# A change to a kernel

A Trainium2 kernel in raw Bass. Each change is traced through the code before it is run; then its result is given, and at the end why.

## The inputs

From the reference program:

~~~python
kernel_name = 'mk_adaln_attn_ffn_d1_seqx_r4_e42df1'
~~~

The reference program's inputs, by name, type and shape:

~~~text
x: float32 [32, 64, 1024]
itok_B_0_15: int32 [32]
itok_B_1_14: int32 [32]
L0_cond_weights: float32 [16, 64, 64]
L0_attn_Wq: float32 [1024, 1024]
L0_attn_Wk: float32 [1024, 1024]
L0_attn_Wv: float32 [1024, 1024]
L0_attn_Wo: float32 [1024, 1024]
L0_cond2_weight: float32 [16, 1024, 1024]
L0_ffn_gate_w: float32 [1025, 3]
L0_ffn_gate_b: float32 [3]
L0_ffn_w1: float32 [3, 1024, 1024]
L0_ffn_b1: float32 [3, 1024]
L0_ffn_w2: float32 [3, 1024, 1024]
L0_ffn_b2: float32 [3, 1024]
~~~

## The kernel

This version passes the check below. Parts that the changes do not touch are left out, as marked.

~~~python
from contextlib import ExitStack
import numpy as np
import concourse.bass as bass
from concourse import mybir
F32 = mybir.dt.float32
F32R = mybir.dt.float32r
I32 = mybir.dt.int32
ALU = mybir.AluOpType
ACT = mybir.ActivationFunctionType
AX = mybir.AxisListType
P = 128
B, T, D = 32, 64, 1024
HEADS, DH = 16, 64
NE = 3
BT = 512
BB = BT // T
NBLK = B * T // BT
NC = D // P
NP = BT // P
# ... lines 20 to 37 stand in the diff
USE_IT = tuple(u + NF // 2 + NC // 2 for u in USE_SLABS)
R_SHIFT, R_PICK, R_COEF, R_STEPS = 9, 21, 33, 44
SPAN0 = 4
C_ID, C_TWO, C_SEL, C_MASK, C_ROT, C_ONE, C_EIGHT, C_FROM, C_TO = 0, 128, 192, 320, 448, 512, 516, 520, 528
C_END = C_TO + BB
def shape_constants():
# ... lines 44 to 52 left out
    plus, minus = np.cos(angle) + np.sin(angle), np.cos(angle) - np.sin(angle)
    c[:, C_ROT:C_ROT + T] = np.concatenate([plus, minus, plus, minus])
    c[:, C_ONE] = 1.0
    c[:, C_EIGHT:C_EIGHT + 4] = tok[:, None] % 4 == np.arange(4)[None, :]
    c[:, C_FROM:C_FROM + BB] = BB - np.arange(BB)
# ... lines 58 to 64 stand in the diff
        snap = (lambda v: v) if fixed else eng.snap
        self.i, self.last = i, last
        self.pos = snap(i * POS_ALL + POS_IT)
        self.fills = [snap(i * FILLS + FILLS0[s]) for s in (0, 3)]
        self.use = [snap(i * USE_IT[j] + USE0[j]) for j in range(2)]
        self.batch = snap(i * BB)
        self.slab = snap(i * NC + NC)
        self.act = snap(i * (NE * NC))
        self.f0 = POS_FLAST if last else POS_F
        self.fuse = (0, 0) if last else USE_SLABS
    def filled(self, off):
        return self.fills[off % RING == 3] + (off // RING + 1)
def build(nc, x_pairs, x_cols, ids_mix, ids_adapter, mix_w, wq, wk, wv, wo, adapter_w, gate_w,
          gate_last, gate_b, w1, b1, w2, b2, consts, out):
    ctx = ExitStack()
    with ctx:
        def sb(name, shape, dt=F32):
            return ctx.enter_context(nc.sbuf_tensor(name, shape, dt))
        def sem(name):
            return ctx.enter_context(nc.semaphore(name))
# ... lines 85 to 90 stand in the diff
        ot_hi = sb("ot_hi", [P, NC, BT], F32R)
        ot_lo = sb("ot_lo", [P, NC, BT], F32R)
        yy = sb("yy", [P, NC, BB, 2, T], F32R)
        xT = sb("xT", [P, NC, BT])
        scratch = sb("scratch", [P, 4 * D])
        x_nat = scratch[:, :].rearrange("p (n d) -> p n d", n=NP)
# ... lines 97 to 104 left out
        mix = qk_land[:, 1].rearrange("p c h u i -> p (c h u i)")[:, 0:NP * P].rearrange("p (n k) -> p n k", n=NP)
# ... lines 106 to 126 left out
        idm = sb("idm", [1, B], I32)
        ida = sb("ida", [1, B], I32)
# ... lines 129 to 146 left out
        banks = ctx.enter_context(nc.psum_tensor("banks", [P, 8, 512], F32))
        GB = [0, 1]
# ... lines 149 to 155 stand in the diff
            return banks[:, pair[0]:pair[1] + 1, :].rearrange("p a (n h t) -> p (a n) h t", n=2, h=2)
# ... lines 157 to 166 stand in the diff
        w_lo = sem("w_lo")
        x_hi, x_lo = sem("x_hi"), sem("x_lo")
        mixw_hi, mixw_lo = sem("mixw_hi"), sem("mixw_lo")
        gwr_hi, gwr_lo = sem("gwr_hi"), sem("gwr_lo")
        mixed = sem("mixed")
        h_hi, h_lo = sem("h_hi"), sem("h_lo")
        gemm_done = sem("gemm_done")
        drained = [sem("drained0"), sem("drained1")]
# ... lines 175 to 180 left out
        pv_done, o_hi, o_lo = sem("pv_done"), sem("o_hi"), sem("o_lo")
        x1_hi, x1_lo = sem("x1_hi"), sem("x1_lo")
        y_copied, abs_summed = sem("y_copied"), sem("abs_summed")
        yt_done, y_hi, y_lo = sem("yt_done"), sem("y_hi"), sem("y_lo")
        lt_done, lt_copied = sem("lt_done"), sem("lt_copied")
        router_mm, router_exp, picked_mm = sem("router_mm"), sem("router_exp"), sem("picked_mm")
        r_step = sem("r_step")
        coef_ready, coef_spread = sem("coef_ready"), sem("coef_spread")
        spans_ready = sem("spans_ready")
        act_scaled, act_hi, act_lo = sem("act_scaled"), sem("act_hi"), sem("act_lo")
        bias_added = sem("bias_added")
        out_stored = [sem("out_stored0"), sem("out_stored1")]
# ... lines 193 to 198 stand in the diff
            first = eng.value_load(spans[0:1, 0, bass.ds(e, 1)], min_val=0, max_val=BB - SPAN0)
            size = eng.value_load(spans[0:1, 1, bass.ds(e, 1)], min_val=SPAN0, max_val=BB)
# ... lines 201 to 205 left out
        def _(sp):
            def fill(pos, s, src):
                sp.wait_ge(w_hi, pos + 1)
                sp.wait_ge(w_lo, pos + 1)
                sp.dma_start(raw[:, s, :], src).then_inc(raw_ready[s], 16)
# ... lines 211 to 230 stand in the diff
            sp.dma_start(gw_last[:, :], gate_last.to_broadcast((P, NE))).then_inc(const_landed, 16)
            sp.dma_start(gb[:, :], gate_b.to_broadcast((P, NE))).then_inc(const_landed, 16)
            sp.dma_start(b1_t[:, :, :], b1).then_inc(const_landed, 16)
            sp.dma_start(b2_t[:, :, :], b2).then_inc(const_landed, 16)
            with sp.Fori(0, NC) as m:
                for j in range(2):
                    sp.wait_ge(w_hi, m * SLAB0 + (j + 1))
                    if j == 1:
# ... lines 239 to 252 stand in the diff
                k = Counts(sp, i, last)
                if not last:
# ... lines 255 to 271 stand in the diff
                            for s in range(RING):
                                fill(k.pos + (g * RING + (k.f0 + (e * 2 + j) * NC + s)), s,
                                     w[g * RING + (e * NC + s), :, :])
                if not last:
                    with sp.If(i < NBLK - 2):
                        sp.wait_ge(act_lo, k.act + NE * NC)
# ... lines 278 to 291 stand in the diff
                even, odd = qk_land[:, j, :, :, 0, :], qk_land[:, j, :, :, 1, :]
                pool.wait_ge(qk_landed[j], slab * 16 + 16)
                pool.wait_ge(w_hi, pos + 1)
# ... lines 295 to 318 left out
            def iteration(i, last):
                k = Counts(pool, i, last)
# ... lines 321 to 327 stand in the diff
                    softmax(k.slab + (NC - 1))
                    zero_mix()
                for n in range(NC):
                    use = k.fuse[n % 2] + NF // 2 - NC // 2 + n // 2
                    done = k.use[n % 2] + (use + 2)
                    if not last:
                        done = pool.snap(done)
# ... lines 335 to 347 left out
        def _(pe):
# ... lines 349 to 352 left out
            def wait_piece(pos):
                pe.wait_ge(w_hi, pos + (1 + RING))
                pe.wait_ge(w_lo, pos + (1 + RING))
# ... lines 356 to 361 left out
            def chunks(s, bank, src, cs, ready=None, span=(0, BB)):
# ... lines 363 to 365 left out
                for c in cs:
                    if ready is not None:
                        ready_hi, ready_lo, base = ready
                        pe.wait_ge(ready_hi, base + (c + 1))
                        pe.wait_ge(ready_lo, base + (c + 1))
                    w = slice(c * P, c * P + P)
                    hi, lo = moving(src, c, span)
                    mm = three(dst, w_hi_t[:, s, w], w_lo_t[:, s, w], hi, lo, c == 0, c == NC - 1)
                return mm
            def gemm(pos, s, bank, use, src, ready=None, n=1, span=(0, BB)):
# ... lines 376 to 387 stand in the diff
                    for p in range(NP):
                        w = slice(p * P, p * P + P)
                        mm = three(banks[:, MB[c % 4], w], ha_hi[:, c, w], ha_lo[:, c, w],
                                   mix_hi[:, p, :], mix_lo[:, p, :], True, True)
                    mm.then_inc(mixed, 1)
            def turn_probs(slab):
                pe.wait_ge(sm_probs, slab + 1)
                pe.wait_ge(v_hi, slab + 1)
                pe.wait_ge(v_lo, slab + 1)
                for h in range(2):
                    for p in range(NP):
                        mm = pe.transpose(banks[:, TB[h], p * P:p * P + P], probs[:, h, p, :], ident)
                    mm.then_inc(pt_done, 1)
            def outputs(slab, pair):
# ... lines 402 to 409 left out
            def turn_values(copied):
                pe.wait_ge(drained[0], copied)
                for p in range(NP):
                    w = slice(p * P, p * P + P)
                    mm = pe.transpose(banks[:, TB[0], w], vT[:, w], ident)
                mm.then_inc(vt_done, 1)
            def scores(slab):
                pe.wait_ge(qk_hi, slab * 2 + 2)
                pe.wait_ge(qk_lo, slab * 2 + 2)
                for p in range(NP):
                    for h in range(2):
                        w, r = slice(p * P, p * P + P), slice(h * DH, h * DH + DH)
# ... lines 422 to 443 stand in the diff
                    wait_turned(k, b - 1)
                for c in range(NC):
                    mm = pe.matmul(banks[:, TB[1], c * T:c * T + T], y_nat[:, c * P:c * P + P],
                                   cst[:, C_TWO:C_TWO + T], start=True, stop=True)
                mm.then_inc(yt_done, 1)
            def wait_turned(k, b):
# ... lines 450 to 457 stand in the diff
                gemm(pos, 0, 0, m * 2, "ha", (h_hi, h_lo, 0) if first else None)
                gemm(pos + 1, 1, 1, m, "ha")
                if not first:
                    turn_probs(m - 1)
                gemm(pos + 2, 2, 0, m * 2 + 1, "ha", n=2)
                if not first:
# ... lines 464 to 469 stand in the diff
            pe.wait_ge(gwr_lo, 1)
            plain_slab(0, True)
            with pe.Fori(1, NC) as m:
                plain_slab(m, False)
            for n in range(2):
                wait_piece(POS_O0 + n)
                pe.wait_ge(drained[n], USE_SLABS[n] + 1)
                chunks(n, GB[n], "ot", range(NC - 1), (o_hi, o_lo, 0) if n == 0 else None)
            turn_probs(NC - 1)
# ... lines 479 to 513 stand in the diff
            def expert_piece(k, f, g, ready=None, span=(0, BB)):
                src = "ha" if f // NC % 2 else "yy"
                gemm(k.pos + (g * RING + (k.f0 + f)), f % RING, f % 2,
                     k.use[f % 2] + (g * 2 + (k.fuse[f % 2] + f // 2)), src, ready, 1, span)
# ... lines 518 to 523 stand in the diff
                for c in range(NC):
                    for u in range(2):
                        mm = pe.matmul(dst, gw_two[:, c, :], yy[:, c, :, u, :],
                                       start=(c == 0 and u == 0), stop=(c == NC - 1 and u == 1))
                mm.then_inc(lt_done, 1)
                expert_piece(k, 0, 0)
                pe.wait_ge(abs_summed, k.batch + BB)
# ... lines 531 to 575 left out
                    for_span(pe, k, e, pieces)
# ... lines 577 to 595 stand in the diff
        @block.scalar
        def _(act):
            def copy(dst, src):
                return act.activation(dst, src, ACT.Copy)
            def split(pos, s, filled, n=1):
                act.wait_ge(raw_ready[s], filled * 16)
                if not (isinstance(pos, int) and pos < RING):
# ... lines 603 to 616 stand in the diff
                act.wait_ge(drained[j], rotated)
                copy(qk_hi_t[:, j, :], rot[:, j, :]).then_inc(qk_hi, 1)
            def exp(slab):
                act.wait_ge(sm_shift, slab + 1)
                act.activation(probs, probs, ACT.Exp).then_inc(sm_exp, 1)
            def probs_hi(slab):
                for h in range(2):
                    act.wait_ge(pt_done, slab * 2 + (h + 1))
                    copy(pt_hi_t[:, h, :], banks[:, TB[h], :]).then_inc(pt_hi, 1)
            def copy_values(done):
                act.wait_ge(gemm_done, done)
                copy(vT, banks[:, GB[0], :]).then_inc(drained[0], 1)
            def values_hi(slab):
                act.wait_ge(vt_done, slab + 1)
                copy(v_hi_t[:, :, :].rearrange("p n k -> p (n k)"), banks[:, TB[0], :]).then_inc(v_hi, 1)
            def out_hi(slab, m, pair):
                act.wait_ge(pv_done, slab + 1)
                for h in range(2):
                    r = slice(h * DH, h * DH + DH)
                    ins = copy(ot_hi[r, m, :].rearrange("p (n t) -> p n t", n=NP), o_banks(pair)[r, :, h, :])
                ins.then_inc(o_hi, 1)
# ... lines 638 to 646 stand in the diff
                yt = banks[:, TB[1], :].rearrange("p (c t) -> p c t", c=NC)
                copy(yy[:, :, b, 0, :], yt).then_inc(y_hi, 1)
                for u, t in enumerate((slice(VISION, T), slice(0, VISION))):
                    ins = act.activation(junk[:, :, t], yt[:, :, t], ACT.Abs, accum_out=abs_sum_t[:, u, b:b + 1])
                ins.then_inc(abs_summed, 1)
            act.sem_inc(w_hi, RING)
            def plain_slab(m, first):
# ... lines 654 to 662 left out
                if not first:
                    out_hi(m - 1, m - 1, YB)
# ... lines 665 to 673 stand in the diff
            plain_slab(0, True)
# ... lines 675 to 693 stand in the diff
                    split(k.pos + (g * RING + off), off % RING, k.filled(off) + g)
                def activate(e, f, g, func):
                    act.wait_ge(gemm_done, k.pos + (g * RING + (k.f0 + f + 1)))
                    act.activation(act_t[:, f % 2, :], banks[:, GB[f % 2], :], func,
                                   bias=b1_t[:, e, bass.ds(g * RING + f % NC, 1)])\
                        .then_inc(drained[f % 2], 1)
                def scaled_hi(e, m, g):
# ... lines 701 to 707 stand in the diff
                act.wait_ge(lt_done, k.i + 1)
                copy(l_two[:, :], banks[0:8, YB[0], :]).then_inc(lt_copied, 1)
# ... lines 710 to 742 left out
            def iteration(i, last):
                k = Counts(act, i, last)
# ... lines 745 to 768 stand in the diff
                            rotated_hi(slab, 0, k.use[0] + (2 * m + 2))
                        elif piece == "k":
                            ahead(off)
                            rotated_hi(slab, 1, k.use[1] + (m + 2))
# ... lines 773 to 801 stand in the diff
        @block.vector
        def _(dve):
            def minus(dst, src, hi):
                return dve.tensor_tensor(dst, src, hi.bitcast(F32), ALU.subtract)
            def lo_piece(pos, s, n=1):
                dve.wait_ge(w_hi, pos + (1 + RING))
                minus(w_lo_t[:, s, :], raw[:, s, :], w_hi_t[:, s, :]).then_inc(w_lo, n)
# ... lines 809 to 812 left out
            def split_x(blk):
                for p in range(NP):
                    w = slice(p * P, p * P + P)
                    dve.wait_ge(x_hi, blk * NP + (p + 1))
                    minus(ha_lo[:, :, w], x_nat[:, p, :].rearrange("p (c d) -> p c d", c=NC),
# ... lines 818 to 825 stand in the diff
                dve.wait_ge(gemm_done, done)
                dve.tensor_tensor(rot[:, j, :].rearrange("p (b t) -> p b t", b=BB),
                                  banks[:, GB[j], :].rearrange("p (b t) -> p b t", b=BB), rot_f, ALU.mult)\
                    .then_inc(drained[j], 1)
            def rotated_lo(slab, j, rotated):
                dve.wait_ge(qk_hi, slab * 2 + (j + 1))
                dve.wait_ge(drained[j], rotated)
                minus(qk_lo_t[:, j, :], rot[:, j, :], qk_hi_t[:, j, :]).then_inc(qk_lo, 1)
# ... lines 834 to 842 left out
            def softmax_sum(slab):
                dve.wait_ge(sm_exp, slab + 1)
                dve.tensor_reduce(row_sum[:, :], pr, AX.X, ALU.add).then_inc(sm_sum, 1)
                dve.wait_ge(sm_sum, slab + 1)
                dve.reciprocal(row_inv[:, :], row_sum[:, :]).then_inc(sm_inv, 1)
            def probs_lo(slab):
                for h in range(2):
                    dve.wait_ge(pt_hi, slab * 2 + (h + 1))
                    minus(pt_lo_t[:, h, :], banks[:, TB[h], :], pt_hi_t[:, h, :]).then_inc(pt_lo, 1)
            def values_lo(slab):
                dve.wait_ge(v_hi, slab + 1)
                minus(v_lo_t[:, :, :].rearrange("p n k -> p (n k)"), banks[:, TB[0], :],
                      v_hi_t[:, :, :].rearrange("p n k -> p (n k)")).then_inc(v_lo, 1)
            def out_lo(slab, m, pair):
                dve.wait_ge(o_hi, slab + 1)
                for h in range(2):
                    r = slice(h * DH, h * DH + DH)
                    ins = minus(ot_lo[r, m, :].rearrange("p (n t) -> p n t", n=NP), o_banks(pair)[r, :, h, :],
                                ot_hi[r, m, :].rearrange("p (n t) -> p n t", n=NP))
                ins.then_inc(o_lo, 1)
            def turned_y(k, b):
                dve.wait_ge(y_hi, k.batch + (b + 1))
                dve.wait_ge(abs_summed, k.batch + (b + 1))
                minus(yy[:, :, b, 1, :], banks[:, TB[1], :].rearrange("p (c t) -> p c t", c=NC),
                      yy[:, :, b, 0, :]).then_inc(y_lo, 1)
# ... lines 868 to 953 left out
            def plain_slab(m, first):
# ... lines 955 to 966 left out
                lo_piece(m * SLAB0 + (SLAB0 + 1), 1)
# ... lines 968 to 976 stand in the diff
            plain_slab(0, True)
            with dve.Fori(1, NC) as m:
                plain_slab(m, False)
            softmax_sum(NC - 1)
# ... lines 981 to 1001 stand in the diff
                    lo_piece(k.pos + (g * RING + off), off % RING)
                def scale(e, f, g=0):
                    if e * NC + f % NC > 1:
                        dve.wait_ge(act_lo, k.act + (g * RING + (e * NC + f % NC - 1)))
                    dve.wait_ge(drained[f % 2], k.use[f % 2] + (g * 2 + (k.fuse[f % 2] + f // 2 + 2)))
# ... lines 1007 to 1071 left out
            def iteration(i, last):
                k = Counts(dve, i, last)
# ... lines 1074 to 1091 stand in the diff
                                softmax_sum(slab - 1)
                            rotate(0, k.pos + (off + 1))
                            rotated_lo(slab, 0, k.use[0] + (2 * m + 2))
                        elif piece == "k":
                            rotate(1, k.pos + (off + 1))
# ... lines 1097 to 1119 stand in the diff
def kernel(**inputs):
    import concourse.bacc as _bacc
# ... lines 1122 to 1156 left out
~~~

## The check

Each version is built for the chip and then run in the instruction-level simulator with its race detector on. The run must end, and the outputs must be finite and agree with the reference within bounds. A version can fail by a data race, a semaphore race, a deadlock, NaN or inf, wrong values, a read of memory that it has not written, or a refusal by the build. The simulator fills memory that was never written with NaN and refuses most reads of bytes that still belong to an earlier tile.

## Change 1, to the kernel above

~~~diff
--- before.py
+++ after.py
@@ -20,18 +20,25 @@
 RING = 4
 GC = 8
 VISION = int(T * 0.3)
+WARM = 13
 WOVEN = ["q", 0, 1, "k", 2, 3, "v", 4, 5, 6, 7]
 NW = len(WOVEN)
-LAST = ["q", 0, 1, "k", 2, 3, 4, 5, 6, 7, "v"]
+NWOVEN = 6
+PLAIN = ["q", "k", "v"]
+FIRST = BB - NWOVEN
+WO = [("o", 0), ("o", 1)]
+for _c in range(NC):
+    WO += [(b, _c) for b in range(FIRST)] + ([("o", _c + 2)] if _c + 2 < NC else [])
+NWO = len(WO)
 SLAB0 = RING
 POS_O0 = NC * SLAB0
-POS_IT = POS_O0 + NC
+POS_IT = POS_O0 + NWO
 NF = NE * 2 * NC
-POS_F = NC * NW
-POS_FLAST = BB * NC
+POS_F = NWOVEN * NW + (NC - NWOVEN) * len(PLAIN)
+POS_FLAST = NWOVEN * NC
 POS_O = POS_F + NF
-POS_ALL = POS_O + NC
-FILLS0 = (NC + NC // RING,) * 3 + (NC // RING,)
+POS_ALL = POS_O + NWO
+FILLS0 = (NC + NWO // RING,) * 3 + (NWO // RING,)
 FILLS = POS_ALL // RING
 USE_SLABS = (2 * NC, NC)
 USE0 = tuple(u + NC // 2 for u in USE_SLABS)
@@ -58,7 +65,9 @@
     c[:, C_TO:C_TO + BB] = 1 + np.arange(BB)
     return c
 def order(m):
-    return WOVEN if m < NC - 1 else LAST
+    return WOVEN if m < NWOVEN else PLAIN
+def slab_pos(m):
+    return min(m, NWOVEN) * NW + max(m - NWOVEN, 0) * len(PLAIN)
 class Counts:
     def __init__(self, eng, i, last):
         fixed = isinstance(i, int)
@@ -85,6 +94,7 @@
         raw = sb("raw", [P, RING, D])
         w_hi_t = sb("w_hi_t", [P, RING, D], F32R)
         w_lo_t = sb("w_lo_t", [P, RING, D], F32R)
+        warm = raw[:, RING - 1, 0:BT]
         qk_land = sb("qk_land", [P, 2, NC, 2, 2, 32])
         ha_hi = sb("ha_hi", [P, NC, BT], F32R)
         ha_lo = sb("ha_lo", [P, NC, BT], F32R)
@@ -149,7 +159,7 @@
         YB = [2, 3]
         TB = [4, 5]
         SB = [6, 7]
-        MB = TB + SB
+        MB = GB + [TB[0], YB[1]]
         CB = [SB[0], SB[1], YB[0]]
         ident = cst[:, C_ID:C_ID + P]
         def o_banks(pair):
@@ -157,10 +167,11 @@
         const_landed = sem("const_landed")
         ids_landed = sem("ids_landed")
         mix_zeroed = sem("mix_zeroed")
+        warm_zeroed = sem("warm_zeroed")
         gw_zeroed = sem("gw_zeroed")
         raw_ready = [sem(f"raw_ready{s}") for s in range(RING)]
         qk_landed = [sem("q_landed"), sem("k_landed")]
-        x_landed = sem("x_landed")
+        x_landed = [sem("x_landed0"), sem("x_landed1")]
         mix_landed = sem("mix_landed")
         xT_landed = [sem("xT_landed0"), sem("xT_landed1")]
         w_hi = sem("w_hi")
@@ -193,6 +204,15 @@
         block = ctx.enter_context(nc.Block())
         N_CONST = 7
         HC = NC // 2
+        def load_mix(eng, blk, zeroed):
+            eng.wait_ge(mix_zeroed, zeroed)
+            for b in range(BB):
+                a = eng.value_load(idm[0:1, bass.ds(blk * BB + b, 1)], min_val=0, max_val=15)
+                h = b % 2
+                eng.dma_start(mix[h * T:h * T + T, b // 2, h * T:h * T + T], mix_w[a, :, :])\
+                   .then_inc(mix_landed, 16)
+        def out_banks(m):
+            return YB if m >= NWOVEN else SB
         def adapter_banks(k, b):
             return ((YB, SB)[b % 2], 2) if k.last else (YB, 1)
         def for_span(eng, k, e, body):
@@ -211,20 +231,17 @@
             def land(m, js=(0, 1)):
                 for j, w in [(j, (wq, wk)[j]) for j in js]:
                     sp.dma_start(qk_land[:, j], w[m, :, :]).then_inc(qk_landed[j], 16)
-            def load_mix(blk, zeroed):
-                sp.wait_ge(mix_zeroed, zeroed)
-                for b in range(BB):
-                    a = sp.value_load(idm[0:1, bass.ds(blk * BB + b, 1)], min_val=0, max_val=15)
-                    h = b % 2
-                    sp.dma_start(mix[h * T:h * T + T, b // 2, h * T:h * T + T], mix_w[a, :, :])\
-                      .then_inc(mix_landed, 16)
+            def load_tokens(blk):
+                for h in range(2):
+                    p = slice(h * NP // 2, (h + 1) * NP // 2)
+                    sp.dma_start(x_nat[:, p, :], x_pairs[blk, :, p, :]).then_inc(x_landed[h], 16)
             def load_x(blk, zeroed):
-                sp.dma_start(x_nat, x_pairs[blk, :, :, :]).then_inc(x_landed, 16)
-                load_mix(blk, zeroed)
+                load_tokens(blk)
+                load_mix(sp, blk, zeroed)
             sp.dma_start(idm[:, :], ids_mix).then_inc(ids_landed, 16)
-            sp.dma_start(x_nat, x_pairs[0, :, :, :]).then_inc(x_landed, 16)
+            load_tokens(0)
             sp.wait_ge(ids_landed, 16)
-            load_mix(0, 1)
+            load_mix(sp, 0, 1)
             sp.dma_start(ida[:, :], ids_adapter).then_inc(const_landed, 16)
             sp.dma_start(cst[:, :], consts).then_inc(const_landed, 16)
             sp.dma_start(gw[:, :, :], gate_w).then_inc(const_landed, 16)
@@ -239,14 +256,18 @@
                         sp.wait_ge(mixw_lo, 1)
                     land(m, (j,))
                 fill(m * SLAB0 + 2, 2, wv[m, :, :])
-            for n in range(6):
-                fill(POS_O0 + n, n % RING, wo[n, :, :])
+            def fill_wo(pos0, js, blk):
+                ids = [sp.value_load(ida[0:1, bass.ds(blk * BB + b, 1)], min_val=0, max_val=15)
+                       for b in range(FIRST)]
+                for j in js:
+                    b, c = WO[j]
+                    fill(pos0 + j, j % RING, wo[c, :, :] if b == "o" else adapter_w[ids[b] * NC + c, :, :])
+            sp.wait_ge(const_landed, 16 * N_CONST)
+            fill_wo(POS_O0, range(6), 0)
             sp.wait_ge(pt_done, 2 * NC)
             sp.wait_ge(vt_done, NC)
             load_x(1, 2)
-            for n in range(6, NC):
-                fill(POS_O0 + n, n % RING, wo[n, :, :])
-            sp.wait_ge(const_landed, 16 * N_CONST)
+            fill_wo(POS_O0, range(6, NWO), 0)
             def iteration(i, last):
                 if not last:
                     mixw = sp.snap(i + 2)
@@ -255,17 +276,26 @@
                     land(0, (0,))
                     sp.wait_ge(mixw_lo, mixw)
                     land(0, (1,))
-                for b in range(BB):
-                    a = sp.value_load(ida[0:1, bass.ds(i * BB + b, 1)], min_val=0, max_val=15)
-                    for w, piece in enumerate(range(NC) if last else order(b)):
-                        off = b * (NC if last else NW) + w
-                        if piece == "v":
-                            fill(k.pos + off, off % RING, wv[b, :, :])
-                            if b < NC - 1:
-                                sp.wait_ge(w_hi, k.pos + (b * NW + WOVEN.index("k") + 1 + RING))
-                                land(b + 1)
-                        elif isinstance(piece, int):
-                            fill(k.pos + off, off % RING, adapter_w[a * NC + piece, :, :])
+                def adapters(b):
+                    return sp.value_load(ida[0:1, bass.ds(i * BB + b, 1)], min_val=0, max_val=15) * NC
+                if last:
+                    for b in range(FIRST, BB):
+                        a = adapters(b)
+                        for c in range(NC):
+                            off = (b - FIRST) * NC + c
+                            fill(k.pos + off, off % RING, adapter_w[a + c, :, :])
+                else:
+                    for m in range(NC):
+                        a = adapters(m + FIRST) if m < NWOVEN else None
+                        for w, piece in enumerate(order(m)):
+                            off = slab_pos(m) + w
+                            if piece == "v":
+                                fill(k.pos + off, off % RING, wv[m, :, :])
+                                if m < NC - 1:
+                                    sp.wait_ge(w_hi, k.pos + (slab_pos(m) + order(m).index("k") + 1 + RING))
+                                    land(m + 1)
+                            elif isinstance(piece, int):
+                                fill(k.pos + off, off % RING, adapter_w[a + piece, :, :])
                 for e in range(NE):
                     for j, w in enumerate((w1, w2)):
                         with sp.Fori(0, NC // RING) as g:
@@ -278,14 +308,14 @@
                         blk = nc.s_assert_within(i + 2, 2, NBLK - 1, skip_runtime_bounds_check_because=
                                                  "the branch is taken only where i + 2 is a block")
                         load_x(blk, i + 3)
-                    for n in range(NC):
-                        fill(k.pos + (POS_O + n), n % RING, wo[n, :, :])
+                    fill_wo(k.pos + POS_O, range(NWO), i + 1)
             with sp.Fori(0, NBLK - 1) as i:
                 iteration(i, False)
             iteration(NBLK - 1, True)
         @block.gpsimd
         def _(pool):
             pool.memset(mix, 0.0).then_inc(mix_zeroed, 1)
+            pool.memset(warm, 0.0).then_inc(warm_zeroed, 1)
             pool.memset(gw_two[:, :, :].bitcast(F32), 0.0).then_inc(gw_zeroed, 1)
             def take(j, slab, pos, s):
                 r = raw[:, s, :].rearrange("p (c h u i) -> p c h u i", c=NC, h=2, u=2)
@@ -321,7 +351,7 @@
                 if not last:
                     for m in range(NC):
                         for j, what in enumerate("qk"):
-                            off = m * NW + order(m).index(what)
+                            off = slab_pos(m) + order(m).index(what)
                             take(j, k.slab + m, k.pos + off, off % RING)
                         if m > 0:
                             softmax(k.slab + (m - 1))
@@ -376,12 +406,12 @@
                 wait_piece(pos)
                 pe.wait_ge(drained[bank], use + 1)
                 chunks(s, GB[bank], src, range(NC), ready, span).then_inc(gemm_done, n)
-            def mix_tokens(blk):
+            def mix_tokens(blk, cs=range(NC)):
                 pe.wait_ge(mixw_hi, blk + 1)
                 pe.wait_ge(mixw_lo, blk + 1)
                 pe.wait_ge(x_hi, blk * NP + NP)
                 pe.wait_ge(x_lo, blk * NP + NP)
-                for c in range(NC):
+                for c in cs:
                     if c >= len(MB):
                         pe.wait_ge(h_hi, blk * NC + (c - 3))
                         pe.wait_ge(h_lo, blk * NC + (c - 3))
@@ -422,22 +452,23 @@
                         mm = three(banks[:, SB[h], w], qk_hi_t[r, 0, w], qk_lo_t[r, 0, w],
                                    qk_hi_t[r, 1, w], qk_lo_t[r, 1, w], True, True)
                 mm.then_inc(score_done, 1)
-            def adapter_piece(k, b, c, off):
-                wait_piece(k.pos + off)
+            def adapter_piece(pos, s, batch, b, c, pair):
+                wait_piece(pos)
                 if b == 0:
-                    pe.wait_ge(x1_hi, k.batch + (c + 1))
-                    pe.wait_ge(x1_lo, k.batch + (c + 1))
-                pair, lag = adapter_banks(k, b)
-                if c == 0 and b >= lag:
-                    pe.wait_ge(y_copied, k.batch + (b - lag + 1))
+                    pe.wait_ge(x1_hi, batch + (c + 1))
+                    pe.wait_ge(x1_lo, batch + (c + 1))
                 still = yy[:, c, b, :, :].rearrange("p u t -> p (u t)")
                 for half in range(2):
                     w = slice(half * 512, half * 512 + 512)
-                    pe.matmul(banks[:, pair[half], :], still, w_hi_t[:, off % RING, w],
-                              start=(c == 0), stop=False)
-                    mm = pe.matmul(banks[:, pair[half], :], still, w_lo_t[:, off % RING, w],
+                    pe.matmul(banks[:, pair[half], :], still, w_hi_t[:, s, w], start=(c == 0), stop=False)
+                    mm = pe.matmul(banks[:, pair[half], :], still, w_lo_t[:, s, w],
                                    start=False, stop=(c == NC - 1))
                 mm.then_inc(gemm_done, 1)
+            def next_adapter(k, b, c, off):
+                pair, lag = adapter_banks(k, b)
+                if c == 0:
+                    pe.wait_ge(y_copied, k.batch + (b - lag + 1))
+                adapter_piece(k.pos + off, off % RING, k.batch, b, c, pair)
             def turn_y(k, b):
                 pe.wait_ge(y_copied, k.batch + (b + 1))
                 if b > 0:
@@ -450,8 +481,13 @@
                 pe.wait_ge(y_hi, k.batch + (b + 1))
                 pe.wait_ge(y_lo, k.batch + (b + 1))
                 pe.wait_ge(abs_summed, k.batch + (b + 1))
-            def project(pos0, use, n, ready=None):
-                gemm(pos0 + n, n % RING, n % 2, use[n % 2] + n // 2, "ot", ready)
+            def project(pos0, use, batch, js):
+                for j in js:
+                    b, c = WO[j]
+                    if b == "o":
+                        gemm(pos0 + j, j % RING, c % 2, use[c % 2] + c // 2, "ot")
+                    else:
+                        adapter_piece(pos0 + j, j % RING, batch, b, c, (YB, SB)[b])
             ones = cst[:, C_ONE:C_ONE + 1].to_broadcast((P, P))
             def plain_slab(m, first):
                 pos = m * SLAB0
@@ -464,6 +500,9 @@
                     outputs(m - 1, YB)
                 turn_values(m * 2 + 3)
                 scores(m)
+            pe.wait_ge(warm_zeroed, 1)
+            for _ in range(WARM):
+                pe.matmul(banks[:, GB[0], :], warm[:, 0:P], warm, start=True, stop=True)
             mix_tokens(0)
             pe.wait_ge(const_landed, 16 * N_CONST)
             pe.wait_ge(gwr_hi, 1)
@@ -479,35 +518,36 @@
             outputs(NC - 1, YB)
             for n in range(2):
                 chunks(n, GB[n], "ot", [NC - 1], (o_hi, o_lo, 0)).then_inc(gemm_done, 1)
-            for n in range(2, NC):
-                project(POS_O0, USE_SLABS, n)
+            project(POS_O0, USE_SLABS, 0, range(2, NWO))
             def woven_slab(k, m):
                 slab = k.slab + m
                 for w, piece in enumerate(order(m)):
-                    off = m * NW + w
+                    off = slab_pos(m) + w
                     if piece == "q":
                         gemm(k.pos + off, off % RING, 0, k.use[0] + 2 * m, "ha",
                              (h_hi, h_lo, k.batch + NC) if m == 0 else None)
                     elif piece == "k":
                         gemm(k.pos + off, off % RING, 1, k.use[1] + m, "ha")
                         if m > 0:
-                            if m > 1:
-                                wait_turned(k, m - 2)
+                            wait_turned(k, min(m, BB - 1))
                             turn_probs(slab - 1)
                     elif piece == "v":
                         gemm(k.pos + off, off % RING, 0, k.use[0] + (2 * m + 1), "ha")
+                        if m == NWOVEN:
+                            pe.wait_ge(y_copied, k.batch + BB)
                         if m > 0:
-                            outputs(slab - 1, SB)
-                        if m == NC - 1:
-                            turn_y(k, m)
+                            outputs(slab - 1, out_banks(m))
+                        if m == NWOVEN:
+                            turn_y(k, BB - 1)
+                        if m >= NWOVEN:
                             turn_values(k.use[0] + (2 * m + 3))
                     else:
-                        adapter_piece(k, m, piece, off)
-                        if piece == 4 and m < NC - 1:
+                        next_adapter(k, m + FIRST, piece, off)
+                        if piece == 4:
                             turn_values(k.use[0] + (2 * m + 3))
                         if piece == 5 and m > 0:
-                            turn_y(k, m - 1)
-                if m > 0:
+                            turn_y(k, m + FIRST - 1)
+                if 0 < m < NWOVEN:
                     pe.wait_ge(o_hi, slab)
                     pe.wait_ge(o_lo, slab)
                 scores(slab)
@@ -518,6 +558,9 @@
             def experts(k):
                 if k.last:
                     turn_y(k, BB - 1)
+                else:
+                    pe.wait_ge(o_hi, k.slab + (NC - 1))
+                    pe.wait_ge(o_lo, k.slab + (NC - 1))
                 pe.wait_ge(y_hi, k.batch + BB)
                 pe.wait_ge(y_lo, k.batch + BB)
                 dst = banks[0:GC, YB[0], :].rearrange("p (b t) -> p b t", b=BB)
@@ -577,19 +620,24 @@
             def iteration(i, last):
                 k = Counts(pe, i, last)
                 if last:
-                    for b in range(BB):
+                    turn_y(k, 0)
+                    for b in range(FIRST, BB):
                         for c in range(NC):
-                            adapter_piece(k, b, c, b * NC + c)
-                            if c == 3 and b > 0:
+                            next_adapter(k, b, c, (b - FIRST) * NC + c)
+                            if c == 3:
                                 turn_y(k, b - 1)
                     experts(k)
                     return
-                mix_tokens(i + 1)
+                mix_tokens(i + 1, range(4))
+                turn_y(k, 0)
+                mix_tokens(i + 1, (4, 5))
+                turn_y(k, 1)
+                mix_tokens(i + 1, (6, 7))
                 for m in range(NC):
                     woven_slab(k, m)
                 experts(k)
-                for n in range(NC):
-                    project(k.pos + POS_O, [k.use[j] + (USE_SLABS[j] + NF // 2) for j in range(2)], n)
+                project(k.pos + POS_O, [k.use[j] + (USE_SLABS[j] + NF // 2) for j in range(2)], k.slab,
+                        range(NWO))
             with pe.Fori(0, NBLK - 1) as i:
                 iteration(i, False)
             iteration(NBLK - 1, True)
@@ -603,14 +651,14 @@
                     act.wait_ge(gemm_done, pos - (RING - 1))
                 copy(w_hi_t[:, s, :], raw[:, s, :]).then_inc(w_hi, n)
             def split_x(blk):
-                act.wait_ge(x_landed, blk * 16 + 16)
                 for p in range(NP):
+                    act.wait_ge(x_landed[p // (NP // 2)], blk * 16 + 16)
                     copy(ha_hi[:, :, p * P:p * P + P], x_nat[:, p, :].rearrange("p (c d) -> p c d", c=NC))\
                         .then_inc(x_hi, 1)
                 act.wait_ge(mix_landed, blk * (16 * BB) + 16 * BB)
                 copy(mix_hi[:, :, :], mix).then_inc(mixw_hi, 1)
-            def mixed_hi(blk):
-                for c in range(NC):
+            def mixed_hi(blk, cs=range(NC)):
+                for c in cs:
                     act.wait_ge(mixed, blk * NC + (c + 1))
                     copy(ha_hi[:, c, :], banks[:, MB[c % 4], :]).then_inc(h_hi, 1)
             def rotated_hi(slab, j, rotated):
@@ -638,9 +686,8 @@
             def x1_piece(batch, n, added):
                 act.wait_ge(drained[n % 2], added)
                 copy(yy[:, n, :, 0, :], xT[:, n, :].rearrange("p (b t) -> p b t", b=BB)).then_inc(x1_hi, 1)
-            def copy_y(k, b, done):
+            def copy_y(b, done, pair):
                 act.wait_ge(gemm_done, done)
-                pair, _ = adapter_banks(k, b)
                 copy(y_nat, banks[:, pair[0]:pair[0] + 2, :].rearrange("p a n -> p (a n)")).then_inc(y_copied, 1)
             def turned_y(k, b):
                 act.wait_ge(yt_done, k.batch + (b + 1))
@@ -665,9 +712,11 @@
                 split(m * SLAB0 + (SLAB0 + 1), 1, m + 2)
                 values_hi(m)
             split_x(0)
+            mixed_hi(0, range(NC - 2))
             split(0, 0, 1)
+            mixed_hi(0, [NC - 2])
             split(1, 1, 1)
-            mixed_hi(0)
+            mixed_hi(0, [NC - 1])
             act.wait_ge(const_landed, 16 * N_CONST)
             act.wait_ge(gw_zeroed, 1)
             copy(gw_two[:, :, 0:NE], gw[:, :, :]).then_inc(gwr_hi, 1)
@@ -675,19 +724,20 @@
             with act.Fori(1, NC) as m:
                 plain_slab(m, False)
             exp(NC - 1)
-            split(POS_O0 + 2, 2, FILLS0[2] - 1)
+            k0 = Counts(act, 0, False)
+            split(POS_O0 + 2, 2, k0.filled(2 - NWO))
             probs_hi(NC - 1)
             out_hi(NC - 1, NC - 1, YB)
-            k0 = Counts(act, 0, False)
-            def project_piece(pos, filled, n, batch, use):
-                split(pos, (n + 3) % RING, filled)
-                x1_piece(batch, n, use[n % 2] + (n // 2 + 2))
-            for n in range(NC):
-                off = n + 3 - NC
-                filled = k0.filled(off) if off >= 0 else FILLS0[(n + 3) % RING] - (1 if off < -RING else 0)
-                project_piece(POS_IT + off, filled, n, 0, USE_SLABS)
-                if n == 3:
-                    split_x(1)
+            def project(k, off0, batch, use, split_next):
+                for j, (b, n) in enumerate(WO):
+                    if j == NWO - 1:
+                        copy_y(0, k.pos + (off0 + j), YB)
+                    split(k.pos + (off0 + j + 3), (j + 3) % RING, k.filled(off0 + j + 3))
+                    if b == "o":
+                        x1_piece(batch, n, use[n % 2] + (n // 2 + 2))
+                        if n == 3:
+                            split_next()
+            project(k0, -NWO, 0, USE_SLABS, lambda: split_x(1))
             def experts(k):
                 def split_ahead(f, g=0):
                     off = k.f0 + f + 3
@@ -701,7 +751,7 @@
                     act.wait_ge(act_scaled, k.act + (g * RING + (e * NC + m + 1)))
                     copy(ha_hi[:, g * RING + m, :], scaled_t[:, m % 2, :]).then_inc(act_hi, 1)
                 if k.last:
-                    copy_y(k, BB - 1, k.pos + k.f0)
+                    copy_y(BB - 1, k.pos + k.f0, SB)
                     turned_y(k, BB - 1)
                 else:
                     exp(k.slab + (NC - 1))
@@ -745,24 +795,31 @@
                 def ahead(off):
                     split(k.pos + (off + 3), (off + 3) % RING, k.filled(off + 3))
                 if last:
-                    for b in range(BB):
+                    turned_y(k, 0)
+                    copy_y(1, k.pos, SB)
+                    for b in range(FIRST, BB):
                         for c in range(NC):
-                            ahead(b * NC + c) if c or not b else None
-                            if c == 0 and b > 0:
-                                copy_y(k, b - 1, k.pos + b * NC)
-                                ahead(b * NC + c)
-                            if c == 4 and b > 0:
+                            off = (b - FIRST) * NC + c
+                            if c == 0 and b > FIRST:
+                                copy_y(b - 1, k.pos + off, adapter_banks(k, b - 1)[0])
+                            ahead(off)
+                            if c == 4:
                                 turned_y(k, b - 1)
                     experts(k)
                     return
-                mixed_hi(i + 1)
+                mixed_hi(i + 1, range(4))
+                turned_y(k, 0)
+                copy_y(1, k.pos, SB)
+                mixed_hi(i + 1, (4, 5))
+                turned_y(k, 1)
+                mixed_hi(i + 1, (6, 7))
                 for m in range(NC):
                     slab = k.slab + m
                     for w, piece in enumerate(order(m)):
-                        off = m * NW + w
+                        off = slab_pos(m) + w
                         if piece == "q":
-                            if m > 0:
-                                copy_y(k, m - 1, k.pos + off)
+                            if 0 < m <= NWOVEN:
+                                copy_y(m + FIRST - 1, k.pos + off, YB)
                             ahead(off)
                             if m > 0:
                                 exp(slab - 1)
@@ -773,29 +830,25 @@
                             if m > 0:
                                 probs_hi(slab - 1)
                         elif piece == "v":
-                            if m == NC - 1:
-                                copy_y(k, m, k.pos + off)
                             ahead(off)
                             copy_values(k.pos + (off + 1))
                             if m > 0:
-                                out_hi(slab - 1, m - 1, SB)
-                            if m == NC - 1:
-                                turned_y(k, m)
+                                out_hi(slab - 1, m - 1, out_banks(m))
+                            if m == NWOVEN:
+                                turned_y(k, BB - 1)
+                            if m >= NWOVEN:
                                 values_hi(slab)
                         else:
                             ahead(off)
-                            if piece == 4 and m < NC - 1:
+                            if piece == 4:
                                 values_hi(slab)
                             if piece == 6 and m > 0:
-                                turned_y(k, m - 1)
+                                turned_y(k, m + FIRST - 1)
                 experts(k)
-                for n in range(NC):
-                    off = POS_O + n + 3
-                    project_piece(k.pos + off, k.filled(off), n, k.slab,
-                                  [k.use[j] + (USE_SLABS[j] + NF // 2) for j in range(2)])
-                    if n == 3:
-                        with act.If(i < NBLK - 2):
-                            split_x(i + 2)
+                def split_next():
+                    with act.If(i < NBLK - 2):
+                        split_x(i + 2)
+                project(k, POS_O, k.slab, [k.use[j] + (USE_SLABS[j] + NF // 2) for j in range(2)], split_next)
             with act.Fori(0, NBLK - 1) as i:
                 iteration(i, False)
             iteration(NBLK - 1, True)
@@ -818,8 +871,8 @@
                           ha_hi[:, :, w]).then_inc(x_lo, 1)
                 dve.wait_ge(mixw_hi, blk + 1)
                 minus(mix_lo[:, :, :], mix, mix_hi[:, :, :]).then_inc(mixw_lo, 1)
-            def mixed_lo(blk):
-                for c in range(NC):
+            def mixed_lo(blk, cs=range(NC)):
+                for c in cs:
                     dve.wait_ge(h_hi, blk * NC + (c + 1))
                     minus(ha_lo[:, c, :], banks[:, MB[c % 4], :], ha_hi[:, c, :]).then_inc(h_lo, 1)
             def rotate(j, done):
@@ -968,9 +1021,11 @@
                 values_lo(m)
                 softmax_max(m)
             split_x(0)
+            mixed_lo(0, range(NC - 2))
             lo_piece(0, 0)
+            mixed_lo(0, [NC - 2])
             lo_piece(1, 1)
-            mixed_lo(0)
+            mixed_lo(0, [NC - 1])
             dve.wait_ge(const_landed, 16 * N_CONST)
             dve.wait_ge(gwr_hi, 1)
             minus(gw_two[:, :, 4:4 + NE], gw[:, :, :], gw_two[:, :, 0:NE]).then_inc(gwr_lo, 1)
@@ -981,21 +1036,24 @@
             lo_piece(POS_O0 + 2, 2)
             probs_lo(NC - 1)
             out_lo(NC - 1, NC - 1, YB)
-            def project_piece(pos, blk, n, ahead, batch, use):
-                if n % HC == 0:
-                    dve.wait_ge(xT_landed[n // HC], blk * 16 + 16)
-                dve.wait_ge(gemm_done, pos + 1)
-                dve.tensor_tensor(xT[:, n, :], banks[:, GB[n % 2], :], xT[:, n, :], ALU.add)\
-                    .then_inc(drained[n % 2], 1)
-                lo_piece(ahead, (n + 3) % RING)
-                dve.wait_ge(x1_hi, batch + (n + 1))
-                dve.wait_ge(drained[n % 2], use[n % 2] + (n // 2 + 2))
-                minus(yy[:, n, :, 1, :], xT[:, n, :].rearrange("p (b t) -> p b t", b=BB),
-                      yy[:, n, :, 0, :]).then_inc(x1_lo, 1)
-            for n in range(NC):
-                project_piece(POS_O0 + n, 0, n, POS_O0 + n + 3, 0, USE_SLABS)
-                if n == 3:
-                    split_x(1)
+            def project(pos0, blk, batch, use, split_next):
+                for j, (b, n) in enumerate(WO):
+                    if b != "o":
+                        lo_piece(pos0 + j + 3, (j + 3) % RING)
+                        continue
+                    if n % HC == 0:
+                        dve.wait_ge(xT_landed[n // HC], blk * 16 + 16)
+                    dve.wait_ge(gemm_done, pos0 + j + 1)
+                    dve.tensor_tensor(xT[:, n, :], banks[:, GB[n % 2], :], xT[:, n, :], ALU.add)\
+                        .then_inc(drained[n % 2], 1)
+                    lo_piece(pos0 + j + 3, (j + 3) % RING)
+                    dve.wait_ge(x1_hi, batch + (n + 1))
+                    dve.wait_ge(drained[n % 2], use[n % 2] + (n // 2 + 2))
+                    minus(yy[:, n, :, 1, :], xT[:, n, :].rearrange("p (b t) -> p b t", b=BB),
+                          yy[:, n, :, 0, :]).then_inc(x1_lo, 1)
+                    if n == 3:
+                        split_next()
+            project(POS_O0, 0, 0, USE_SLABS, lambda: split_x(1))
             def experts(k):
                 def ahead(f, g=0):
                     off = k.f0 + f + 3
@@ -1074,18 +1132,23 @@
                 def ahead(off):
                     lo_piece(k.pos + (off + 3), (off + 3) % RING)
                 if last:
-                    for b in range(BB):
+                    turned_y(k, 0)
+                    for b in range(FIRST, BB):
                         for c in range(NC):
-                            ahead(b * NC + c)
-                            if c == 4 and b > 0:
+                            ahead((b - FIRST) * NC + c)
+                            if c == 4:
                                 turned_y(k, b - 1)
                     experts(k)
                     return
-                mixed_lo(i + 1)
+                mixed_lo(i + 1, range(4))
+                turned_y(k, 0)
+                mixed_lo(i + 1, (4, 5))
+                turned_y(k, 1)
+                mixed_lo(i + 1, (6, 7))
                 for m in range(NC):
                     slab = k.slab + m
                     for w, piece in enumerate(order(m)):
-                        off = m * NW + w
+                        off = slab_pos(m) + w
                         ahead(off)
                         if piece == "q":
                             if m > 0:
@@ -1097,23 +1160,24 @@
                             rotated_lo(slab, 1, k.use[1] + (m + 2))
                             if m > 0:
                                 probs_lo(slab - 1)
-                        elif piece == "v" and m > 0:
-                            out_lo(slab - 1, m - 1, SB)
-                            if m == NC - 1:
-                                turned_y(k, m)
+                        elif piece == "v":
+                            if m > 0:
+                                out_lo(slab - 1, m - 1, out_banks(m))
+                            if m == NWOVEN:
+                                turned_y(k, BB - 1)
+                            if m >= NWOVEN:
                                 values_lo(slab)
-                        elif piece == 4 and m < NC - 1:
+                        elif piece == 4:
                             values_lo(slab)
                         elif piece == 6 and m > 0:
-                            turned_y(k, m - 1)
+                            turned_y(k, m + FIRST - 1)
                     softmax_max(slab)
                 experts(k)
-                for n in range(NC):
-                    project_piece(k.pos + (POS_O + n), i + 1, n, k.pos + (POS_O + n + 3), k.slab,
-                                  [k.use[j] + (USE_SLABS[j] + NF // 2) for j in range(2)])
-                    if n == 3:
-                        with dve.If(i < NBLK - 2):
-                            split_x(i + 2)
+                def split_next():
+                    with dve.If(i < NBLK - 2):
+                        split_x(i + 2)
+                project(k.pos + POS_O, i + 1, k.slab, [k.use[j] + (USE_SLABS[j] + NF // 2) for j in range(2)],
+                        split_next)
             with dve.Fori(0, NBLK - 1) as i:
                 iteration(i, False)
             iteration(NBLK - 1, True)
~~~

### Trace

**1. Hunks.**
- Constants: NWOVEN=6, FIRST=2, NWO=24; POS_O0=32, POS_IT=56, POS_F=72, POS_FLAST=48, POS_O=120, POS_ALL=144; FILLS0=(14,14,14,6), FILLS=36.
- `order`, `slab_pos`: six slabs of 11 pieces, two of 3.
- `warm`: a view of raw slot 3. MB moves from banks 4,5,6,7 to `GB + [TB[0], YB[1]]` = 0,1,4,3.
- Semaphores: `warm_zeroed` added, `x_landed` split in two. `load_mix` moves out, `out_banks` is added.
- SP: two x DMAs, `fill_wo` over WO, adapters 2..7 in the iteration.
- Pool: a memset of warm, and new `take` offsets.
- PE: warm matmuls, `mix_tokens(cs)`, `adapter_piece`/`next_adapter`, new `project`, turn order, `experts` waits.
- ACT: `split_x`, `mixed_hi(cs)`, `copy_y`, `project`, iteration order.
- DVE: `mixed_lo(cs)`, `project`, iteration order.

**2. Position arithmetic.** WO is j=0 o0, 1 o1, 2 (0,0), 3 (1,0), 4 o2, 5 (0,1), 6 (1,1), 7 o3, and so on to 16 o6, 19 o7, 20 (0,6), 21 (1,6), 22 (0,7), 23 (1,7). The length is 2+16+6=24. The starts 32, 56, 72, 48, 120 and 144 are all multiples of 4, so `j % RING` and `f % RING` match the absolute slots. Before POS_IT, slots 0..2 have 8 plain fills and 6 in the projection, 14 each. Slot 3 has only 6. Those equal FILLS0. For off=2-24=-22, `filled` gives 14+(-6+1)=9, the ninth fill of slot 2. The counts hold.

**3. Warm matmuls.** Does PE read NaN? `pool.memset(warm, 0.0).then_inc(warm_zeroed, 1)` precedes `pe.wait_ge(warm_zeroed, 1)`. Operands are fp32, 128 stationary columns and 512 moving, writing bank 0, one full bank. The next writer of raw slot 3 is the fill of position 35, waiting for `w_hi` and `w_lo` of 36. Those counts come only after projections that the same PE queue runs after the warm matmuls. The PSUM page of the Trainium skill says matmuls complete in program order, so the slot is free. The mix write to bank 0 follows on the same engine.

**4. x halves.** `split_x` waits `x_landed[p // 2]` at blk*16+16. Each half has its own semaphore, so one half's engines cannot fill the other's count. p=0,1 read half 0 and p=2,3 half 1. Closed.

**5. SP order.** `fill_wo` loads `ida` registers after `sp.wait_ge(const_landed, 16 * N_CONST)`, now moved ahead of it. All seven DMAs were issued earlier by SP, so this wait ends. The first six fills stop at position 37, then `load_x(1, 2)`, then the rest. ACT's `split_next` sits at j=7, having split position 42 in that step, and fills up to 42 do not depend on block 1's x. No cycle appears.

**6. Woven turns.** PE at slab m, piece "k", waits for turned y of `min(m, 7)`. y1 is turned before slab 0; y2 in slab 1 at piece 5, ..., y6 in slab 5; y7 in slab 6 at "v". So m=1 needs y1, m=2 needs y2, m=6 needs y6, m=7 needs y7: each is issued earlier. `next_adapter` for b=m+2 waits `y_copied` of batch+m+2. ACT's `copy_y(m + FIRST - 1, ...)` at "q" of slab m supplies it, and for m=0 copies of y0 and y1 do. No deadlock here. In the last iteration adapter 2 also waits for two copies, and both precede it on ACT.

**7. Banks 0, 1 and 4 under the new MB.** Projection now holds y0 in YB (banks 2,3) and y1 in SB (6,7) as it ends. Can mix c=0 or 1 hit an undrained GB bank? Piece (0,7) waits `x1_hi` and `x1_lo` of batch+8. `x1_lo` for n=7 comes after the DVE adds for o6 and o7, so banks 0 and 1 are drained. Bank 4's last use before the first iteration is `turn_probs(NC - 1)`, whose copies feed the final attention output, whose `o_hi`/`o_lo` are awaited before the closing chunks. These close.

**8. Bank 3 for mix c=3.** Who reads bank 3 last? y0's second half accumulates there: `adapter_piece` uses `(YB, SB)[b]`, so piece j=22 finishes banks 2 and 3. ACT reads both in `copy(y_nat, banks[:, pair[0]:pair[0] + 2, :]...)`, called at `j == NWO - 1` as `copy_y(0, k.pos + (off0 + j), YB)`. In the first pass k.pos=56, off0=-24, j=23, so it waits `gemm_done` 55, that is piece 22 complete. It increments `y_copied` to 1 when finished.

PE, after piece 22, runs piece 23 at position 55, whose `wait_piece` needs `w_hi` and `w_lo` of 60. ACT's split of position 55 is issued at j=20 (32+20+3), before the copy at j=23. The wait therefore says nothing about the copy. Piece 23 writes banks 6,7.

PE then enters iteration 0 with `mix_tokens(i + 1, range(4))`. Its waits are `mixw_hi`/`mixw_lo` at 2 and `x_hi`/`x_lo` at 8. All come from `split_x(1)`, called at n=3, j=7. For c=0..3 the guard `if c >= len(MB)` is false, so no `h_hi` wait is executed. At c=3 it writes `banks[:, MB[3], w]` = bank 3.

**9. Is there some other edge?** The next PE wait on `y_copied` is in `turn_y(k, 0)`, placed after all four mix pieces. The `mixed` increments go from PE to ACT, the wrong direction. ACT's split of position 58, after the copy, is awaited only by the "v" piece of slab 0. Queue order on PE does not cover an ACT read. So the matmul write of bank 3 and the ACT read of bank 3 are unordered, on the same partitions. The PSUM page says a TensorE write and a ScalarE read of one bank × quadrant at once are a collision, not arbitrated, with mostly wrong data for the reader.

**10. Later passes.** After experts of iteration 0, `project` repeats with off0=120: the copy waits for 56+143=199, then iteration 1's mix c=3 has the same missing edge. The old MB avoided YB, and old y was not pending across this boundary, so this pairing is new. Mix c=7 also uses bank 3 but follows `turn_y(k, 0)`, whose wait orders y0's copy. Only c=3 is exposed.

**11. Remaining places.** Copying y1 from SB waits for k.pos, all of piece 23, and no mix piece uses 6 or 7. Slab 0's first adapter writes bank 3 after "q" has waited `h_hi`/`h_lo` for the whole block, closing the mix reads. Aliases of `y_nat` and the combine reads before the projection lie in left-out lines and carry no weight here.

**12. Weighing.** Counts, slots and turn order agree, and no cycle was found. The missing edge of steps 8 and 9 lies on every path into iterations 0, 1 and 2. A favourable timing, with ACT copying while PE runs piece 23 and three mix pieces, could leave values right, but it creates no order. The expected first failure is the detector reporting a PSUM race on bank 3.

Verdict before the run: it fails with a data race (chance of passing: 9 in 100).

### Result

The version failed with a data race.

~~~text
PsumBankConflict: PSUM bank conflict (core 0): PE WRITE(banks) and the earlier Activation READ(banks) both use PSUM bank 3, partitions 0-31, and nothing orders them: the earlier instruction is Activation instruction #150 and engine PE is only synchronized with Activation instructions through #147.
Prior Instruction I-19581 : ACT Activation wait:S[gemm_done]>=55 out=[dt.float32@scratch_set+2048:[[4096, 128], [1, 1024]]] in=[dt.float32@banks_set+1024:[[4096, 128], [1, 1024]], 0, 1, 0] func=ActivationFunctionType.Copy  update:S[y_copied]++1
Current Instruction I-4088 :  PE Matmult out=[dt.float32@banks_set+1536:[[4096, 128], [1, 128]]] in=[dt.float32r@v_hi_t_set:[[512, 128], [1, 128]], dt.float32r@ha_hi_set+1536:[[4096, 128], [1, 128]]] start_tensor_calc=True stop_tensor_calc=False tile_size=(128, 128) tile_position=(0, 0) 
~~~

## Trying a fix

Steps 8 and 9 found it: PE I-4088 writes bank 3 while ACT I-19581 reads it, ordered only through #147. A `y_copied` wait before c=3 cures that. The same slip in `MB`: slab 0's "q" writes bank 0 without awaiting c=4's readers, count `k.batch + NC + 5`.

~~~diff
--- before.py
+++ after.py
@@ -629,9 +629,13 @@
                     experts(k)
                     return
-                mix_tokens(i + 1, range(4))
+                mix_tokens(i + 1, range(3))
+                pe.wait_ge(y_copied, k.batch + 1)
+                mix_tokens(i + 1, [3])
                 turn_y(k, 0)
                 mix_tokens(i + 1, (4, 5))
                 turn_y(k, 1)
                 mix_tokens(i + 1, (6, 7))
+                pe.wait_ge(h_hi, k.batch + (NC + 5))
+                pe.wait_ge(h_lo, k.batch + (NC + 5))
                 for m in range(NC):
                     woven_slab(k, m)
~~~

`y_copied` stands at `k.batch` + 1 once y0 is copied, before ACT's first `mixed_hi` of the iteration, so the wait ends and orders bank 3. The `h_hi` and `h_lo` waits order bank 0; ACT and DVE reach c=4 without slab 0, so no cycle arises. Bank 1 follows all eight "q" chunk waits. The remaining risk is a hidden conflict in left-out lines, chiefly aliases of scratch or `junk`. Chance of passing: 80 in 100.

The patched version deadlocked.

~~~text
DeadlockException: Deadlock detected!
simulate(): machine quiescent with 10 timeline(s) still parked — deadlock:
  Core 0: ACT waits for SP, SP waits for ACT.
  The program has branches, so an instruction said to be still to come may never run.
  Core 0: ACT is stuck at I-20283 (EventSemaphore, just before kernel.py:651): raw_ready1 (Sem106) is 496 and must be >= 512. SP I-568 (DMACopy, kernel.py:230) adds 16 on each pass of its loop, and SP is stuck in that loop at I-1251; 47 more instructions would add to it.
  Core 0: SP is stuck at I-1251 (EventSemaphore, just before kernel.py:230): w_hi (Sem116) is 129 and must be >= 130. ACT I-19661 (Activation, kernel.py:651) adds 1 on each pass of its loop, and ACT is stuck in that loop at I-20283; 200 more instructions would add to it.
[cut]
~~~

### A second try, on top of the first

The bank 3 message is gone; a deadlock that it hid now shows, and step 12's "no cycle was found" missed it. SP's `w_hi` 129 means pieces through 124 are split. ACT lacks slot 1's 32nd fill, 14 + 69//4 + 1: offset 69, slab 7's "q", split by slab 6's `ahead(66)`. Pool issues `take` for it only after `softmax(slab 5)`, which likely (left-out lines) waits for ACT's `exp` and DVE's `softmax_sum` of slab 5. Both stand after `ahead(66)`. SP's wait for 130 merely follows. PLAIN's three pieces equal the lookahead, so the change closed this cycle. Both calls must precede `ahead` in slab 6 alone: DVE's `lo_piece` waits for the same split. Moving only ACT's call would leave the DVE half.

~~~diff
--- before.py
+++ after.py
@@ -825,6 +825,8 @@
                             if 0 < m <= NWOVEN:
                                 copy_y(m + FIRST - 1, k.pos + off, YB)
+                            if m == NWOVEN:
+                                exp(slab - 1)
                             ahead(off)
-                            if m > 0:
+                            if m > 0 and m != NWOVEN:
                                 exp(slab - 1)
                             rotated_hi(slab, 0, k.use[0] + (2 * m + 2))
@@ -1154,7 +1156,9 @@
                     for w, piece in enumerate(order(m)):
                         off = slab_pos(m) + w
+                        if piece == "q" and m == NWOVEN:
+                            softmax_sum(slab - 1)
                         ahead(off)
                         if piece == "q":
-                            if m > 0:
+                            if m > 0 and m != NWOVEN:
                                 softmax_sum(slab - 1)
                             rotate(0, k.pos + (off + 1))
~~~

Slab 5's scores need nothing from offset 69, so `exp` and `softmax_sum` can finish, Pool can take slab 7's "q", and ACT's split and DVE's `lo_piece` follow. Each call still runs once per slab, so no count moves. Slab 7's own lookahead reaches expert pieces that SP fills, so it needs no move. The risk left is a later race or cycle in the experts or the last iteration, which no run has reached. Chance of passing: 77 in 100.

The patched version passed the check.

The pass confirms both patches together: no race or deadlock shows, and the later passes run. It does not prove the bank 0 waits or either moved call alone; the patched version was not run on a chip. The second try guessed at Pool's left-out `softmax` waits. The increment of `raw_ready` in Pool's `take` is left out too, and the printed part of the deadlock message names only ACT and SP. The pass agrees with this reading but does not show those lines. The first patch adds real order with waits, and the second moves the two calls ahead of the wait that blocked them. Given up are c=3's overlap with y0's copy and "q"'s with c=4's readers.

## Why change 1 failed

Two rules decide the case. The PSUM page of the Trainium skill states the first: a TensorE write and a ScalarE read of one bank and quadrant must be kept apart by a wait. The chip does not arbitrate, and colliding readers mostly get wrong data, so on a chip the copy of y0 could come out wrong whenever the two overlap. How often they would was not run. Before the change `MB = TB + SB` kept the mix out of banks 0 to 3, so neither y's copy nor the "q" of slab 0 met it.

The second follows from in-order queues: an engine must not wait for a later piece before it issues work on which that piece's producer depends. A lookahead is safe only while what it awaits does not depend on calls queued behind it. Before the change each slab of an iteration had eleven pieces, so three ahead of "q" was still a piece of the same slab, its "k". Pool issues the `take` for that piece before the previous slab's `softmax`, so it did not hang on that softmax.

The trace in hindsight. Steps 8 and 9 decided the first failure.

Step 9 is false in one detail: position 58 "is awaited only by the "v" piece of slab 0". 58 is offset 2, adapter piece 1 in `WOVEN`; "v" is offset 6. The edge is still missing.

Step 6 is false in one detail too: in the last iteration adapter 2 does not wait for two copies. There `lag` is 2, so `next_adapter` waits for `y_copied` of `k.batch + 1`, one copy, the one that frees YB. Its "No deadlock here" holds for the turns and copies that it lists, but it never followed the splits three pieces ahead. The cycle in slab 6 lay there, and step 12's "no cycle was found" rested on that gap.

The trace also missed a second race: "q" of slab 0 writes bank 0 at chunk 0 after its own ready wait for `h_hi`/`h_lo` of base+1 and mix c=7's for base+4, while mix c=4 in bank 0 is read until base+5. Step 7 looked at bank 0 only before the mix. This race has not been run on its own.

The failing run confirmed bank 3 in the first pass. Step 10's later passes ran only in the patched version, with the wait in place. Step 11 set left-out aliases aside.

To carry over. When a change moves PSUM banks or carries a result across a phase boundary, list each bank's last reader on another engine and find the wait before the next phase's first write; check the writes after that phase too, since a per-chunk ready wait may cover only its first chunk. When it shortens a phase, follow each lookahead into the next one and ask what its producer still needs from calls queued behind it.
